# A change to a kernel

A Trainium2 kernel in raw Bass. Each change is traced through the code before it is run; then its result is given, and at the end why.

## The inputs

From the reference program:

~~~python
kernel_name = 'mk_lm_tower_d1_tok_ids512_r4_312ec1'
~~~

The reference program's inputs, by name, type and shape:

~~~text
x: int32 [128, 128]
L0_tok_pos_table: float32 [512, 128]
L0_tok_nest_table: float32 [16, 128]
L0_tok_seg_table: float32 [8, 128]
L0_tok_W: float32 [384, 128]
L0_attn_wq: float32 [128, 8, 64]
L0_attn_bq: float32 [8, 64]
L0_attn_wk: float32 [128, 8, 64]
L0_attn_bk: float32 [8, 64]
L0_attn_wv: float32 [128, 8, 64]
L0_attn_bv: float32 [8, 64]
L0_attn_wo: float32 [8, 64, 128]
L0_attn_bo: float32 [128]
L0_ffn_router_w: float32 [8, 128]
L0_ffn_router_b: float32 [8]
L0_ffn_fc1_w: float32 [8, 512, 128]
L0_ffn_fc1_b: float32 [8, 512]
L0_ffn_fc2_w: float32 [8, 128, 256]
L0_ffn_fc2_b: float32 [8, 128]
~~~

## The kernel

This version passes the check below. Parts that the changes do not touch are left out, as marked.

~~~python
import numpy as np
import concourse.bass as bass
from concourse import mybir
from concourse.alu_op_type import AluOpType as ALU
from contextlib import ExitStack
S = 128
D = 128
HEADS, HD = 8, 64
PAIRS = HEADS // 2
NEST, SEG = 16, 8
PARTS = 3
CODES = PARTS * (NEST + SEG)
EXPERTS, HID = 8, 256
D2 = D + EXPERTS
FC1 = 2 * HID
GB = 4
OB = 2 * GB
BLK = 256
PART = D + 2
ROW = 2 * PART
TOKEN, BASE, TARGET = D + 1, PART, ROW - 1
WEIGHT = (ROW - 2, D)
GOES_TO = (TARGET, TOKEN)
W1ROW = 2 * FC1 + 4
TOPK = 2
HQ = S // 2
PACK = 2 * S + 2 * HQ
LISTS = TOPK * EXPERTS
XBUFS = 8
WBUFS = 4
NEG_INF = -10000000000.0
HUGE = 3.0e38
EPS = 1e-5
LEAD = 64
SW_LEAD = 16
PER_SEQUENCE = ("project", "probsT", "mix", "scale1")
def octet_steps(octets_done):
    steps = []
    def late(*step):
        if step[1] + octets_done * (OB if step[0] in PER_SEQUENCE else 2) >= 0:
            steps.append(step)
    for k in range(OB):
        half, n = k // GB, k % GB
        steps.append(("scores", k))
        steps.append(("query", half + 1, n))
        late("scale1", k - 1)
        steps.append(("max", k))
        steps.append(("key", half + 1, n))
        if octets_done == 0 and k == 0:
            steps.extend(("value", 0, n) for n in range(GB))
            steps.append(("onehot", 2))
        if n == 0:
            steps.append(("embed", half + 2))
        elif n == 1:
            steps.append(("embed_r", half + 2))
        elif n == 2:
            steps.append(("normT", half + 2))
        elif n == 3:
            late("route_ranks", half - 2)
        late("probsT", k - 1)
        late("project", k - 2)
        steps.append(("exp", k, 0))
        late("mix", k - 1)
        if n == 0:
            steps.append(("embed_add", half + 2))
            steps.append(("stats", half + 2))
            late("route_rows", half - 3)
        elif n == 1:
            steps.append(("norm", half + 2))
            late("route_top", half - 2)
        elif n == 2:
            steps.append(("xlo", half + 2))
            late("route_choose", half - 2)
            late("route_norm", half - 1)
        elif n == 3:
            steps.append(("onehot", half + 3))
            late("route_scale", half - 1)
            late("route_weight", half - 2)
        steps.append(("scale0", k))
        if n == 0:
            steps.append(("rstd", half + 2))
            late("scatter", half - 3, 0, GB)
        elif n == 1:
            late("scatter", half - 3, GB, TOPK * GB)
        elif n == 2:
            late("route_rstd", half - 1)
        elif n == 3:
            steps.append(("residual", half + 1))
        if octets_done == 0:
            steps.extend(("pad", n) for n in ((2 * k, 2 * k + 1) if k < GB else (GB + k,)))
            steps.append(("w1_hi", k))
        if octets_done == 1:
            steps.append(("w1_lo", k))
        steps.append(("exp", k, 1))
        steps.append(("value", half + 1, n))
    return steps
FINAL = (
    ((("route_rows", -3), ("route_top", -2), ("route_choose", -2)), (("scatter", -3, 0, 4),)),
# ... lines 99 to 106 left out
def final_steps():
    steps = []
    for k in range(OB):
        steps.append(("scores", k))
        if k < GB:
            steps.append(("query", 1, k))
        steps += [("scale1", k - 1), ("max", k)]
        if k < GB:
            steps.append(("key", 1, k))
        steps += [("probsT", k - 1), ("project", k - 2), ("exp", k, 0), ("mix", k - 1)]
        steps += [*FINAL[k][0], ("scale0", k), *FINAL[k][1], ("exp", k, 1)]
        if k < GB:
            steps.append(("value", 1, k))
    steps += [("scale1", OB - 1), ("route_rows", 0), ("scatter", 0, 0, 4)]
    steps += [("probsT", OB - 1), ("project", OB - 2), ("mix", OB - 1), ("project", OB - 1)]
    steps += [(w, 1) for w in ("route_norm", "route_rstd", "route_logits", "route_top", "route_choose", "route_ranks",
                               "route_apply", "route_weight", "route_rows")]
    return steps + [("scatter", 1, 0, 4), ("scatter", 0, 4, 8), ("scatter", 1, 4, 8)]
def first_steps():
    steps = [(w, 0) for w in ("onehot", "split", "embed", "embed_add", "embed_r", "vtable", "stats", "rstd")] + [("onehot", 1)]
    steps += [("norm", 0), ("normT", 0), ("embed", 1), ("embed_add", 1), ("embed_r", 1), ("xlo", 0), ("bias", 0)]
    behind = ((("stats", 1), ("rstd", 1)), (("norm", 1), ("normT", 1)), (("xlo", 1),), (("residual", 0),))
    for n in range(PAIRS):
        steps += [(w, 0, n) for w in ("query", "key")] + [*behind[n]]
    return steps + [("vsplit", 0)]
def build(nc, a, out, codes_dram, xs, spare, nseq):
    F32, F32R, BF16, I32 = mybir.dt.float32, mybir.dt.float32r, mybir.dt.bfloat16, mybir.dt.int32
    ACT = mybir.ActivationFunctionType
    AX = mybir.AxisListType.X
# ... lines 136 to 138 left out
    NT = nseq * S
    PH = NT // BLK + EXPERTS
    R = NT + BLK
    PR = EXPERTS * (R + BLK)
    TRASH = LISTS + EXPERTS
    ctx = ExitStack()
    with ctx:
        def sb(name, shape, dt=F32):
            return ctx.enter_context(nc.sbuf_tensor(name, shape, dt))
        def sem(name):
            return ctx.enter_context(nc.semaphore(name))
        led = []
        def led_sem(name):
            s = sem(name)
            led.append(s)
            return s
        ident = sb("ident", [128, 128])
        causal = sb("causal", [128, PACK]); triangle = sb("triangle", [128, HQ])
        part_code = sb("part_code", [CODES, 1])
        part_mask = sb("part_mask", [CODES, PARTS + 1])
        small = sb("small", [CODES, 4])
# ... lines 160 to 173 left out
        onehot = [sb(f"onehot{i}", [CODES, GB * S], BF16) for i in range(2)]
        h = [sb(f"h{i}", [S, GB, D2]) for i in range(2)]
        stats = sb("stats", [S, GB, 6]); moments = sb("moments", [S, GB, 2])
# ... lines 177 to 181 left out
        kT = [sb(f"kT{i}", [128, PAIRS, GB * S]) for i in range(2)]
        v = [sb(f"v{i}", [S, GB, HEADS * HD]) for i in range(2)]
        taken = [0, 0]
        def scratch(room, parts, cols, dt=F32):
            at = taken[room]
            n = cols // 2 if dt == BF16 else cols
            taken[room] += n
            t = v[room][0:parts].rearrange("p a b -> p (a b)")[:, at:at + n]
            return t if dt == F32 else t.bitcast(dt)
# ... lines 191 to 200 left out
        masked = [sb(f"masked{i}", [S, HEADS, S]) for i in range(2)]
        v_full_t = masked[1][0:CODES].rearrange("p n k -> p (n k)")[:, 0:HEADS * HD]
        v_rest, v_part = [masked[1][0:CODES].rearrange("p n k -> p (n k)")[:, HEADS * HD:].bitcast(BF16)[:, n * HEADS * HD:(n + 1) * HEADS * HD] for n in range(2)]
        neg_max = [sb(f"neg_max{i}", [S, 2, 4]) for i in range(2)]
        probs = [sb(f"probs{i}", [S, HEADS, S]) for i in range(2)]
        sums = [sb(f"sums{i}", [S, 2, 4]) for i in range(2)]
        inv_sums = [sb(f"inv_sums{i}", [S, 2, 6]) for i in range(2)]
        masked_p = [t[:].rearrange("p n k -> p (n k)")[:, 0:2 * PACK].rearrange("p (e c) -> p e c", e=2) for t in masked]
        probs_p = [t[:].rearrange("p n k -> p (n k)")[:, 0:2 * PACK].rearrange("p (e c) -> p e c", e=2) for t in probs]
        slots = (slice(0, S), slice(S, 2 * S), slice(2 * S, 2 * S + HQ), slice(2 * S + HQ, PACK))
        probsT = sb("probsT", [S, HEADS, S])
# ... lines 212 to 252 left out
        ps = ctx.enter_context(nc.psum_tensor("ps", [128, 8, 512], F32))
        SCORES, PROBST, MIX, QUERY, KEY, VALUE = 0, 2, 4, 5, 6, 7
# ... lines 255 to 259 left out
        moments_ready = led_sem("moments_ready"); normed_ready = led_sem("normed_ready"); normT_full = led_sem("normT_full")
        xhi_ready = led_sem("xhi_ready"); xlo_ready = led_sem("xlo_ready")
        qk_full = led_sem("qk_full"); qk_ready = led_sem("qk_ready"); v_full = led_sem("v_full"); v_ready = led_sem("v_ready")
        scores_full = led_sem("scores_full"); masked_ready = led_sem("masked_ready"); max_ready = led_sem("max_ready")
        probs_ready = led_sem("probs_ready"); pTa_full = led_sem("pTa_full"); pTb_full = led_sem("pTb_full")
        pTa_ready = led_sem("pTa_ready"); pTb_ready = led_sem("pTb_ready"); mix_full = led_sem("mix_full")
        mixT_ready = led_sem("mixT_ready")
# ... lines 267 to 298 left out
        def bank_of(kind, G, opening):
            if not opening:
                return VALUE
            return {"embed": (SCORES, PROBST), "embed_r": (SCORES + 1, PROBST + 1), "normT": (VALUE, MIX)}[kind][G]
        def carry_wait(eng):
            eng.sem_inc(wait_carried, 1)
        XB, H1, H2, YB = [0, 7], [1, 3], [2, 4], [5, 6]
        @block.sync
        def _(sp):
# ... lines 308 to 328 left out
            def load_codes(G, par):
                sp.wait_ge(onehot_ready, LEAD + G - 1)
                sp.dma_start(code_rows[par][0:PARTS * NEST], codes_dram[0:1, bass.ds(G * GB * S, GB * S)].broadcast_to([PARTS * NEST, GB * S])).then_inc(codes_in[par], 16)
                sp.dma_start(code_rows[par][PARTS * NEST:CODES], codes_dram[1:2, bass.ds(G * GB * S, GB * S)].broadcast_to([PARTS * SEG, GB * S])).then_inc(codes_in[par], 16)
            def pad_pair(n):
                sp.wait_ge(s_pads, n + 1)
                es = slice(2 * (n % 4), 2 * (n % 4) + 2)
                rows = pad_rows[:].rearrange("p n r c -> p n (r c)")
                if n < 2 * 4:
                    front = xs[n // 4][0:EXPERTS * R].rearrange("(e r) c -> e r c", e=EXPERTS)[es, 0:BLK]
                    sp.dma_start(front.rearrange("n (p r) c -> p n (r c)", r=2), rows).then_inc(s_trash, 16)
                    sp.wait_ge(s_trash, 16 * (n + 1))
                else:
                    for k in range(TOPK):
                        idle = xs[k][EXPERTS * R:PR].rearrange("(n p r) c -> p n (r c)", n=EXPERTS, r=2)
                        sp.dma_start(idle[:, es], rows).then_inc(s_trash, 16)
                    sp.wait_ge(s_trash, 16 * (2 * n - 6))
                sp.sem_inc(s_pads_out, 1)
            def octet(o, steps):
                for st in steps:
                    if st == ("scores", 0) and ("onehot", 3) in steps:
                        load_codes(2 * o + 3, 1)
                    if st == ("scores", 4) and ("onehot", 4) in steps:
                        load_codes(2 * o + 4, 0)
                    if st[0] == "pad":
                        pad_pair(st[1])
                    if st[0] == "route_norm":
                        G = 2 * o + st[1]
                        sp.wait_ge(h2_ready, LEAD + GB * (G + 1))
                        for k in range(TOPK):
                            sp.wait_ge(scattered[st[1] % 2][k], SW_LEAD + 16 * GB * (o + (st[1] - st[1] % 2) // 2))
                            carry_wait(sp)
                        sp.dma_start(normed2[st[1] % 2][:, :, BASE:BASE + D], h2[st[1] % 2][:, :, 0:D]).then_inc(h2_stored[st[1] % 2], 16)
            def load_rows(k, i, j):
                sp.wait_ge(added[j], SW_LEAD + 32 * i)
                carry_wait(sp)
                first = sp.value_load(table[0:1, bass.ds(XBUFS * i + j, 1)], min_val=0, max_val=PR - BLK)
                sp.dma_start(xt[j], xs[k][bass.ds(first, BLK)].rearrange("(p r) c -> p r c", r=2)).then_inc(xt_in[j], 16)
            def load_part(i, j, part):
                if part == 0:
                    sp.wait_ge(added[j], SW_LEAD + 32 * i)
                    carry_wait(sp)
                first = sp.value_load(table[0:1, XBUFS * i + j:XBUFS * i + j + 1], min_val=0, max_val=PR - BLK)
                cols = slice(part * PART, (part + 1) * PART)
                rows = xs[1][bass.ds(first, BLK)].rearrange("(p r) c -> p r c", r=2)
                sp.dma_start(xt[j][:, :, cols], rows[:, :, cols]).then_inc((xt_in, base_in)[part][j], 16)
# ... lines 375 to 407 left out
        def _(pool):
            own = [0]
            def link(ins):
                own[0] += 1
                ins.then_inc(p_own, 1)
                pool.wait_ge(p_own, own[0])
# ... lines 414 to 416 left out
            link(pool.affine_select(out=ident[:], in_=ident[:], compare_op=ALU.not_equal, fill=1.0, base=0,
                                    pattern=[[-1, 128]], channel_multiplier=1))
            pool.tensor_scalar(centre[:], ident[:], -1.0 / D, None, ALU.add).then_inc(s_centre, 1)
            link(pool.memset(bias_o[:, D:D2], 0.0))
            link(pool.memset(triangle[:], HUGE))
            link(pool.affine_select(out=triangle[:], in_=triangle[:], compare_op=ALU.is_ge, fill=NEG_INF, base=-HQ,
                                    pattern=[[-1, HQ]], channel_multiplier=1))
            link(pool.affine_select(out=triangle[:], in_=triangle[:], compare_op=ALU.is_ge, fill=HUGE, base=-HQ,
                                    pattern=[[0, HQ]], channel_multiplier=1))
            link(pool.affine_select(out=triangle[:], in_=triangle[:], compare_op=ALU.is_ge, fill=NEG_INF, base=0,
                                    pattern=[[-1, HQ]], channel_multiplier=1))
            for t in (*probs, masked[0]):
                link(pool.memset(t[:].rearrange("p n k -> p (n k)")[:, 2 * PACK:HEADS * S], 0.0))
            link(pool.memset(causal[:], HUGE))
            for n in (1, 3, 4, 5):
                link(pool.tensor_copy(causal[:, n * HQ:(n + 1) * HQ], triangle[:]))
            link(pool.memset(ones[:], 1.0))
# ... lines 434 to 454 left out
            def step(o, st, opening=False):
                kind, i = st[0], st[1]
                if kind == "rstd":
                    G = 2 * o + i
# ... lines 459 to 464 left out
                elif kind == "route_rstd":
                    G = 2 * o + i
# ... lines 467 to 472 left out
                elif kind in ("route_scale", "route_apply"):
                    G = 2 * o + i
# ... lines 475 to 499 left out
                elif kind == "residual":
                    G = 2 * o + i
# ... lines 502 to 521 left out
                elif kind == "route_ranks":
                    G = 2 * o + i
# ... lines 524 to 581 left out
        def _(act):
# ... lines 583 to 602 left out
            def halve(n, z):
                act.wait_ge(x3T_full, LEAD + n + 1)
                act.wait_ge(h2_full, LEAD + n - 1)
                nc.scalar.copy(x3_hi[z], ps[:, XB[z], 0:BLK]).then_inc(x3hi_ready, 1)
            def weights(n, j, e):
                act.wait_ge(actT_ready, LEAD + 2 * (n - WBUFS + 1))
                carry_wait(act)
                act.dma_start(w1_now[j % WBUFS][:].bitcast(F32), w1_parts[:, bass.ds(e, 1)].bitcast(F32).rearrange("p a c -> p (a c)")).then_inc(w1_in[j % WBUFS], 16)
                act.wait_ge(y_ready, LEAD + n - XBUFS + 1)
                nc.scalar.copy(b2_now[j][:], b2_all[:, bass.ds(e * D, D)]).then_inc(b2_ready, 1)
            def block_of(n, j, experts, last=False, ahead=True):
                z = j % 2
                act.wait_ge(h1_full, LEAD + n + 1)
                act.wait_ge(actT_ready, LEAD + 2 * (n - 1))
                for f in range(2):
                    nc.scalar.activation(gate[z][:, f], ps[:, H1[z], f * BLK:(f + 1) * BLK], ACT.Silu,
                                         bias=b1_now[j % WBUFS][:, f:f + 1]).then_inc(gate_ready, 1)
                if ahead:
                    weights(n + WBUFS - 1, (j + WBUFS - 1) % XBUFS, (experts >> (3 * j)) & (EXPERTS - 1))
                if not last:
                    halve(n + 2, z)
            def step(o, st, opening=False):
# ... lines 625 to 651 left out
                elif kind == "exp":
                    b, par, half = OB * o + i, i % 2, st[2]
                    if half == 0:
                        act.wait_ge(max_ready, LEAD + b + 1)
                        act.wait_ge(pTb_full, LEAD + b - 1)
                    for n in range(4):
                        ins = nc.scalar.activation(probs_p[par][:, half, slots[n]], masked_p[par][:, half, slots[n]], ACT.Exp,
                                                   bias=neg_max[par][:, half, n:n + 1], scale=1.0, accum_out=sums[par][:, half, n:n + 1])
                    ins.then_inc(probs_ready if half else exp0_ready, 1)
                elif kind == "probsT":
                    b, gp, j = OB * o + i, (i // GB) % 2, i % GB
# ... lines 663 to 666 left out
                    nc.scalar.activation(probsT[:, 0:4], ps[:, PROBST].rearrange("p (n k) -> p n k", n=4), ACT.Identity,
                                         scale=rstd_now[gp][:, j:j + 1]).then_inc(pTa_ready, 1)
                    act.wait_ge(pTb_full, LEAD + b + 1)
                    nc.scalar.activation(probsT[:, 4:8], ps[:, PROBST + 1].rearrange("p (n k) -> p n k", n=4), ACT.Identity,
                                         scale=rstd_now[gp][:, j:j + 1]).then_inc(pTb_ready, 1)
                elif kind == "route_ranks":
                    G = 2 * o + i
                    act.wait_ge(gap_ready, LEAD + G + 1)
                    act.wait_ge(weight1_ready, LEAD + G)
                    nc.scalar.activation(gap_exp[:], gap[:], ACT.Exp).then_inc(gap_exp_ready, 1)
                elif kind == "w1_hi":
                    act.wait_ge(s_w1, 16)
# ... lines 679 to 704 left out
            def experts_of(i):
                return act.value_load(table_p[0:1, bass.ds(i, 1)], min_val=0, max_val=EXPERTS ** XBUFS - 1)
# ... lines 707 to 719 left out
        def _(dve):
            own = [0]
            def link(ins):
                own[0] += 1
                ins.then_inc(s_dve, 1)
                dve.wait_ge(s_dve, own[0])
            V = nc.vector
# ... lines 727 to 777 left out
            def invert(par, e):
                V.reciprocal(inv_sums[par][:, e, 0:4].rearrange("p (a r) -> p a r", a=2), sums[par][:, e, 0:2].unsqueeze(2).broadcast_to([S, 2, 2]))
                return V.reciprocal(inv_sums[par][:, e, 4:6], sums[par][:, e, 2:4])
            def step(o, st, opening=False, final=False):
# ... lines 782 to 791 left out
                    V.tensor_tensor(h[par][:, :, 0:D], ps[:, bank_of("embed", G, opening)].rearrange("p (j d) -> p j d", j=GB),
                                    pos_emb[:, 0:D].unsqueeze(1).broadcast_to([S, GB, D]), ALU.add).then_inc(embedded, 1)
# ... lines 794 to 797 left out
                elif kind == "stats":
# ... lines 799 to 803 left out
                    dve.wait_ge(bn_done, LEAD + G + 1)
                    carry_wait(dve)
                    for j in range(GB):
                        ins = V.bn_aggr(moments[:, j], stats[:, j])
# ... lines 808 to 821 left out
                elif kind == "xlo":
                    dve.wait_ge(xhi_ready, LEAD + G + 1)
                    V.tensor_tensor(xT_lo[par][:], ps[:, bank_of("normT", G, opening)], xT_hi[par][:].bitcast(F32), ALU.subtract).then_inc(xlo_ready, 1)
                elif kind == "scores":
                    dve.wait_ge(scores_full, LEAD + b + 1)
                    dve.wait_ge(probs_ready, LEAD + b - 1)
                    V.tensor_tensor(masked_p[par], ps[:, SCORES:SCORES + 2, 0:PACK], causal[:].unsqueeze(1).broadcast_to([S, 2, PACK]),
                                    ALU.min).then_inc(masked_ready, 1)
                elif kind == "max":
                    dve.wait_ge(masked_ready, LEAD + b + 1)
                    V.tensor_reduce(neg_max[par][:, :, 0:2], masked_p[par][:, :, 0:2 * S].rearrange("p e (a k) -> p e a k", a=2), AX, ALU.max, negate=True)
                    V.tensor_reduce(neg_max[par][:, :, 2:4], masked_p[par][:, :, 2 * S:PACK].rearrange("p e (a k) -> p e a k", a=2), AX, ALU.max,
                                    negate=True).then_inc(max_ready, 1)
                elif kind == "value":
                    j = st[2]
                    dve.wait_ge(tab_copied, 5)
                    dve.wait_ge(v_full, LEAD + GB * G + j + 1)
                    dve.wait_ge(mix_full, LEAD + GB * (G - 2) + j + 1)
                    V.tensor_tensor(v[par][:, j], ps[:, VALUE], pos_v[:], ALU.add).then_inc(v_ready, 1)
                elif kind == "scale0":
                    dve.wait_ge(exp0_ready, LEAD + b + 1)
                    dve.wait_ge(scaled0, LEAD + (OB * o if final else b - 1))
                    invert(par, 0).then_inc(inv0_ready, 1)
                    if final:
# ... lines 846 to 849 left out
                elif kind == "scale1":
                    dve.wait_ge(probs_ready, LEAD + b + 1)
                    invert(par, 1).then_inc(inv1_ready, 1)
                    dve.wait_ge(inv1_ready, LEAD + b + 1)
# ... lines 854 to 933 left out
            def raw_logits(G, par):
                dve.wait_ge(rstd2_ready, LEAD + G + 1)
                V.tensor_tensor(raw[:], h2[par][:, :, D:D2], rstd2[:].unsqueeze(2).broadcast_to([S, GB, EXPERTS]), ALU.mult).then_inc(raw_ready, 1)
            def apply_norm(o, i, par):
                for k in range(TOPK):
                    dve.wait_ge(scattered[par][k], SW_LEAD + 16 * GB * (o + (i - par) // 2))
                for j in range(GB):
                    ins = V.tensor_scalar(normed2[par][:, j, 0:D], h2[par][:, j, 0:D], moments2[:, j, 0:1], rstd2[:, j:j + 1],
                                          ALU.subtract, ALU.mult)
                ins.then_inc(normed2_ready, 1)
            def add_bias(G):
                dve.wait_ge(raw_ready, LEAD + G + 1)
                dve.wait_ge(top_at_ready, LEAD + G)
                V.tensor_tensor(logits[:], raw[:],
                                bias_r[:].unsqueeze(1).broadcast_to([S, GB, EXPERTS]), ALU.add).then_inc(logits_ready, 1)
            def group_turn(o, i):
                return o + (0 if i >= 0 else -1)
            table_steps = [0]
            def link_table(ins):
                table_steps[0] += 1
                ins.then_inc(table_own, 1)
                dve.wait_ge(table_own, LEAD + table_steps[0])
            def count_blocks():
                dve.wait_ge(ends_ready, LEAD + 1)
                link_table(V.tensor_copy(ends_f[:, :, 0:EXPERTS], ends[:].rearrange("p (k e) -> p k e", k=TOPK)))
                link_table(V.tensor_tensor(tiles_f[:], ends_f[:, :, 0:EXPERTS], region[0:1], ALU.subtract))
                link_table(V.tensor_scalar(tiles_i[:], tiles_f[:], float(BLK - 1), None, ALU.add))
                link_table(V.tensor_scalar(tiles_i[:], tiles_i[:], 8, None, ALU.logical_shift_right))
                link_table(V.tensor_copy(tiles_9[:, :, 0:EXPERTS], tiles_i[:]))
                link_table(V.scalar_tensor_tensor(origin[:], tiles_9[:], float(-BLK), ends_f[:], ALU.mult, ALU.add))
                link_table(V.tensor_tensor(apart[:], origin[:, :, 1:EXPERTS + 1], ends_f[:, :, 0:EXPERTS], ALU.subtract))
# ... lines 965 to 980 left out
            def rest(n, z):
                dve.wait_ge(x3hi_ready, LEAD + n + 1)
                V.tensor_tensor(x3_lo[z], ps[:, XB[z], 0:BLK], x3_hi[z].bitcast(F32), ALU.subtract).then_inc(x3lo_ready, 1)
            def give(k, i, j):
                dve.wait_ge(fc2_full, LEAD + XBUFS * i + j + 1)
                dve.wait_ge(added[j], SW_LEAD + 32 * i)
                dve.wait_ge(based, LEAD + XBUFS * i + j + 1)
                for r in range(2):
                    ins = V.scalar_tensor_tensor(y[j][:, r, 0:D], ps[:, YB[j % 2], r * D:(r + 1) * D], xt[j][:, r, WEIGHT[k]:WEIGHT[k] + 1],
                                                 xt[j][:, r, BASE:BASE + D], ALU.mult, ALU.add)
                ins.then_inc(y_ready, 1)
            def base(k, i, j, apart=False):
                dve.wait_ge(xt_in[j], LEAD + 16 * (i + 1))
                if apart:
                    dve.wait_ge(base_in[j], LEAD + 16)
                dve.wait_ge(b2_ready, LEAD + XBUFS * i + j + 1)
                for r in range(2):
                    ins = V.scalar_tensor_tensor(xt[j][:, r, BASE:BASE + D], b2_now[j][:], xt[j][:, r, WEIGHT[k]:WEIGHT[k] + 1],
                                                 xt[j][:, r, BASE:BASE + D], ALU.mult, ALU.add)
                ins.then_inc(based, 1)
            def block_of(n, j):
                z = j % 2
                dve.wait_ge(h2_full, LEAD + n + 1)
                dve.wait_ge(fc2_full, LEAD + n - 1)
                for f in range(2):
                    dve.wait_ge(gate_ready, LEAD + 2 * n + f + 1)
                    V.scalar_tensor_tensor(actT[z][:, f], ps[:, H2[z], f * BLK:(f + 1) * BLK], b1_now[j % WBUFS][:, 2 + f:3 + f], gate[z][:, f],
                                           ALU.add, ALU.mult).then_inc(actT_ready, 1)
# ... lines 1009 to 1051 left out
        def _(pe):
            T = nc.tensor
# ... lines 1054 to 1083 left out
            def three(dst, w_hi_, w_lo_, x_hi_, x_lo_):
                T.matmul(dst, w_hi_, x_hi_, start=True, stop=False)
                T.matmul(dst, w_hi_, x_lo_, start=False, stop=False)
                return T.matmul(dst, w_lo_, x_hi_, start=False, stop=True)
            def turned(e, n):
                bank = ps[:, PROBST + e].rearrange("p (c a q) -> p a c q", c=2, a=2)
                return bank[:, n, :, HQ:S] if n < 2 else bank[0:HQ, n - 2, :, 0:HQ]
            def step(o, st, opening=False, final=False):
                kind, i = st[0], st[1]
                G, b, par = 2 * o + i, OB * o + i, i % 2
                if kind == "embed":
                    bank = bank_of(kind, G, opening)
                    if not opening:
                        pe.wait_ge(v_ready, LEAD + GB * (G - 1))
                    pe.wait_ge(onehot_ready, LEAD + G + 1)
                    for j in range(GB):
                        ins = T.matmul(ps[:, bank, j * D:(j + 1) * D], onehot[par][:, j * S:(j + 1) * S], code_table[:, 0:D],
                                       start=True, stop=True)
                    ins.then_inc(embed_full, 1)
                elif kind == "embed_r":
                    bank = bank_of(kind, G, opening)
                    if not opening:
                        pe.wait_ge(v_ready, LEAD + GB * (G - 1) + 1)
                    for j in range(GB):
                        ins = T.matmul(ps[:, bank, j * EXPERTS:(j + 1) * EXPERTS], onehot[par][:, j * S:(j + 1) * S], code_table[:, D:D2],
                                       start=True, stop=True)
                    ins.then_inc(embed_r_full, 1)
                elif kind == "normT":
                    bank = bank_of(kind, G, opening)
                    if not opening:
                        pe.wait_ge(v_ready, LEAD + GB * (G - 1) + 2)
                    elif G == 1:
                        pe.wait_ge(s_bias_o, 1)
                    pe.wait_ge(embedded_r, LEAD + G + 1)
# ... lines 1118 to 1121 left out
                elif kind == "query":
                    pair = st[2]
                    if pair == 0:
                        pe.wait_ge(xlo_ready, LEAD + G + 1)
                        if opening:
                            pe.wait_ge(tab_copied, 5)
                    pe.wait_ge(qk_ready, LEAD + 2 * PAIRS * G + 2 * pair - 1)
                    if not opening:
                        pe.wait_ge(h2_ready, LEAD + GB * (G - 1) + pair - 2)
                    cols = slice(pair * 128, (pair + 1) * 128)
                    three(ps[:, QUERY], w_hi[:, 0, cols], w_lo[:, 0, cols], xT_hi[par][:], xT_lo[par][:]).then_inc(qk_full, 1)
                elif kind == "key":
                    pair = st[2]
                    pe.wait_ge(qk_ready, LEAD + 2 * PAIRS * G + 2 * pair)
                    cols = slice(pair * 128, (pair + 1) * 128)
                    three(ps[:, KEY], w_hi[:, 1, cols], w_lo[:, 1, cols], xT_hi[par][:], xT_lo[par][:]).then_inc(qk_full, 1)
                elif kind == "value":
                    j = st[2]
                    pe.wait_ge(v_ready, LEAD + GB * G + j)
                    if type(o) is int and G == 0:
                        if j == 0:
                            pe.wait_ge(xlo_ready, LEAD + 1)
                            pe.wait_ge(s_vtable, 1)
                    elif final:
                        if j == 1:
                            pe.wait_ge(ranks_ready, LEAD + G - 2)
                    elif j == 0:
                        pe.wait_ge(embedded, LEAD + G + 2)
                    elif j == 1:
                        pe.wait_ge(embedded_r, LEAD + G + 2)
                    elif j == 2:
                        pe.wait_ge(xlo_ready, LEAD + G + 2)
                    else:
                        pe.wait_ge(ranks_ready, LEAD + G - 2)
                    T.matmul(ps[:, VALUE], onehot[par][:, j * S:(j + 1) * S], v_table[:], start=True, stop=True).then_inc(v_full, 1)
                elif kind == "vtable":
                    pe.wait_ge(tab_copied, 2)
                    T.matmul(ps[0:CODES, QUERY], tabT_c[:, 0:CODES], w_raw[:, 2], start=True, stop=True).then_inc(tab_full, 1)
                    T.matmul(ps[:, KEY], tabT_c[:, CODES:CODES + S], w_raw[:, 2], start=True, stop=True).then_inc(tab_full, 1)
                elif kind == "scores":
                    j, gp = i % GB, (i // GB) % 2
                    if j == 0:
                        pe.wait_ge(qk_ready, LEAD + 2 * PAIRS * (2 * o + i // GB + 1))
                    pe.wait_ge(masked_ready, LEAD + b)
                    carry_wait(pe)
                    for n in range(4):
                        high, at = n < 2, j * S
                        for c in range(2):
                            for e in range(2):
                                rows, pair = slice(e * HD, (e + 1) * HD), 2 * c + n % 2
                                ins = T.matmul(ps[c * HQ:(c + 1) * HQ, SCORES + e, slots[n]], qT[gp][rows, pair, at + high * HQ:at + high * HQ + HQ],
                                               kT[gp][rows, pair, at:at + (S if high else HQ)], start=True, stop=True)
                    ins.then_inc(scores_full, 1)
                elif kind == "probsT":
                    if type(o) is int and b == 0:
# ... lines 1177 to 1203 left out
                elif kind == "project":
                    if final and i >= GB - 2:
                        pe.wait_ge(qk_ready, LEAD + 2 * OB * (o + 1))
                        pe.wait_ge(h2_ready, LEAD + b)
                    elif i < OB - 2:
# ... lines 1209 to 1214 left out
                    ins.then_inc(project_full, 1)
                elif kind == "route_ranks":
                    if final:
                        pe.wait_ge(v_ready, LEAD + min(GB * (G + 3) + 1, OB * (o + 1)))
                        pe.wait_ge(ranks_ready, LEAD + G)
                    elif i < 0:
                        pe.wait_ge(v_ready, LEAD + GB * (G + 3) + 3)
                    pe.wait_ge(chosen_ready, LEAD + TOPK * (G + 1))
                    n = TOPK * GB * EXPERTS
                    T.matmul(ps[:, VALUE, 0:n], earlier[:], chosen[:].rearrange("p k j e -> p (k j e)"), start=True, stop=True)
                    T.matmul(ps[:, VALUE, n:2 * n], ones[:], chosen[:].rearrange("p k j e -> p (k j e)"), start=True,
                             stop=True).then_inc(ranks_full, 1)
            def rows_in(n, i, j):
                z = j % 2
                pe.wait_ge(xt_in[j], LEAD + 16 * (i + 1))
                pe.wait_ge(x3lo_ready, LEAD + n - 1)
                for r in range(2):
                    ins = T.transpose(ps[:, XB[z], r * S:(r + 1) * S], xt[j][:, r, 0:D], ident[:])
                ins.then_inc(x3T_full, 1)
            def fc1(i, j, side):
                z, bank, full = j % 2, (H1, H2)[side], (h1_full, h2_full)[side]
                for f in range(2):
                    cols = slice(side * HID + f * 128, side * HID + (f + 1) * 128)
                    lows = slice(FC1 + side * HID + f * 128, FC1 + side * HID + (f + 1) * 128)
                    ins = three(ps[:, bank[z], f * BLK:(f + 1) * BLK], w1_now[j % WBUFS][:, cols], w1_now[j % WBUFS][:, lows],
                                x3_hi[z], x3_lo[z])
                ins.then_inc(full, 1)
            def fc2(n, j, e):
                z = j % 2
                pe.wait_ge(actT_ready, LEAD + 2 * (n + 1))
                pe.wait_ge(y_ready, LEAD + n - 1)
                for r in range(2):
                    for half in range(2):
                        ins = T.matmul(ps[:, YB[z], r * D:(r + 1) * D], actT[z][:, half, r * S:(r + 1) * S],
                                       w2[:, bass.ds(e * 2 * D + half * D, D)], start=(half == 0), stop=(half == 1))
                ins.then_inc(fc2_full, 1)
# ... lines 1251 to 1293 left out
def kernel(**i):
# ... lines 1295 to 1316 left out
    a = {k: nc.dram_tensor("in_" + k, v.shape, mybir.dt.from_np(v.dtype), kind="ExternalInput").ap() for k, v in laid.items()}
    tokens = nseq * S
    out = nc.dram_tensor("out_h", (tokens + (LISTS + EXPERTS) * BLK, D), mybir.dt.float32, kind="ExternalOutput").ap()
    xs = [nc.dram_tensor(f"xs{k}", (EXPERTS * (tokens + 2 * BLK) + k * (LISTS + EXPERTS) * BLK, ROW), mybir.dt.float32, kind="Internal").ap()
          for k in range(TOPK)]
    spare = nc.dram_tensor("spare", (2 * TOPK + XBUFS, D), mybir.dt.float32, kind="Internal").ap()
    codes = nc.dram_tensor("codes", (2, (nseq + 2 * OB) * S), mybir.dt.bfloat16, kind="Internal").ap()
# ... lines 1324 to 1327 left out
~~~

## The check

Each version is built for the chip and then run in the instruction-level simulator with its race detector on. The run must end, and the outputs must be finite and agree with the reference within bounds. A version can fail by a data race, a semaphore race, a deadlock, NaN or inf, wrong values, a read of memory that it has not written, or a refusal by the build. The simulator fills memory that was never written with NaN and refuses most reads of bytes that still belong to an earlier tile.

## Change 1, to the kernel above

~~~diff
--- before.py
+++ after.py
@@ -28,8 +28,7 @@
 LISTS = TOPK * EXPERTS
 XBUFS = 8
 WBUFS = 4
-NEG_INF = -10000000000.0
-HUGE = 3.0e38
+MASKED = -1.0e38
 EPS = 1e-5
 LEAD = 64
 SW_LEAD = 16
@@ -41,58 +40,50 @@
             steps.append(step)
     for k in range(OB):
         half, n = k // GB, k % GB
-        steps.append(("scores", k))
         steps.append(("query", half + 1, n))
-        late("scale1", k - 1)
-        steps.append(("max", k))
         steps.append(("key", half + 1, n))
         if octets_done == 0 and k == 0:
             steps.extend(("value", 0, n) for n in range(GB))
             steps.append(("onehot", 2))
+        steps.append(("scores", k))
+        late("scale1", k - 1)
+        steps.append(("max", k))
+        late("probsT", k - 1)
+        steps.append(("value", half + 1, n))
+        late("project", k - 2)
+        steps.append(("exp", k, 0))
         if n == 0:
-            steps.append(("embed", half + 2))
+            steps += [("embed", half + 2), ("embed_add", half + 2)]
         elif n == 1:
-            steps.append(("embed_r", half + 2))
+            steps += [("embed_r", half + 2), ("norm", half + 2)]
         elif n == 2:
             steps.append(("normT", half + 2))
+            late("route_choose", half - 2)
         elif n == 3:
             late("route_ranks", half - 2)
-        late("probsT", k - 1)
-        late("project", k - 2)
-        steps.append(("exp", k, 0))
+            steps.append(("onehot", half + 3))
+        steps += [("exp", k, 1), ("scale0", k)]
         late("mix", k - 1)
         if n == 0:
-            steps.append(("embed_add", half + 2))
-            steps.append(("stats", half + 2))
+            steps += [("stats", half + 2), ("rstd", half + 2)]
             late("route_rows", half - 3)
-        elif n == 1:
-            steps.append(("norm", half + 2))
-            late("route_top", half - 2)
-        elif n == 2:
-            steps.append(("xlo", half + 2))
-            late("route_choose", half - 2)
-            late("route_norm", half - 1)
-        elif n == 3:
-            steps.append(("onehot", half + 3))
-            late("route_scale", half - 1)
-            late("route_weight", half - 2)
-        steps.append(("scale0", k))
-        if n == 0:
-            steps.append(("rstd", half + 2))
             late("scatter", half - 3, 0, GB)
         elif n == 1:
             late("scatter", half - 3, GB, TOPK * GB)
+            late("route_top", half - 2)
         elif n == 2:
+            late("route_norm", half - 1)
             late("route_rstd", half - 1)
+            steps.append(("xlo", half + 2))
         elif n == 3:
+            late("route_scale", half - 1)
+            late("route_weight", half - 2)
             steps.append(("residual", half + 1))
         if octets_done == 0:
             steps.extend(("pad", n) for n in ((2 * k, 2 * k + 1) if k < GB else (GB + k,)))
             steps.append(("w1_hi", k))
         if octets_done == 1:
             steps.append(("w1_lo", k))
-        steps.append(("exp", k, 1))
-        steps.append(("value", half + 1, n))
     return steps
 FINAL = (
     ((("route_rows", -3), ("route_top", -2), ("route_choose", -2)), (("scatter", -3, 0, 4),)),
@@ -107,16 +98,13 @@
 def final_steps():
     steps = []
     for k in range(OB):
-        steps.append(("scores", k))
         if k < GB:
-            steps.append(("query", 1, k))
-        steps += [("scale1", k - 1), ("max", k)]
-        if k < GB:
-            steps.append(("key", 1, k))
-        steps += [("probsT", k - 1), ("project", k - 2), ("exp", k, 0), ("mix", k - 1)]
-        steps += [*FINAL[k][0], ("scale0", k), *FINAL[k][1], ("exp", k, 1)]
+            steps += [("query", 1, k), ("key", 1, k)]
+        steps += [("scores", k), ("scale1", k - 1), ("max", k), ("probsT", k - 1)]
         if k < GB:
             steps.append(("value", 1, k))
+        steps += [("project", k - 2), ("exp", k, 0), ("exp", k, 1), ("mix", k - 1)]
+        steps += [*FINAL[k][0], ("scale0", k), *FINAL[k][1]]
     steps += [("scale1", OB - 1), ("route_rows", 0), ("scatter", 0, 0, 4)]
     steps += [("probsT", OB - 1), ("project", OB - 2), ("mix", OB - 1), ("project", OB - 1)]
     steps += [(w, 1) for w in ("route_norm", "route_rstd", "route_logits", "route_top", "route_choose", "route_ranks",
@@ -153,7 +141,7 @@
             led.append(s)
             return s
         ident = sb("ident", [128, 128])
-        causal = sb("causal", [128, PACK]); triangle = sb("triangle", [128, HQ])
+        causal = sb("causal", [128, PACK], BF16); ident_b = sb("ident_b", [128, 128], BF16); triangle = sb("triangle", [128, HQ])
         part_code = sb("part_code", [CODES, 1])
         part_mask = sb("part_mask", [CODES, PARTS + 1])
         small = sb("small", [CODES, 4])
@@ -205,7 +193,6 @@
         probs = [sb(f"probs{i}", [S, HEADS, S]) for i in range(2)]
         sums = [sb(f"sums{i}", [S, 2, 4]) for i in range(2)]
         inv_sums = [sb(f"inv_sums{i}", [S, 2, 6]) for i in range(2)]
-        masked_p = [t[:].rearrange("p n k -> p (n k)")[:, 0:2 * PACK].rearrange("p (e c) -> p e c", e=2) for t in masked]
         probs_p = [t[:].rearrange("p n k -> p (n k)")[:, 0:2 * PACK].rearrange("p (e c) -> p e c", e=2) for t in probs]
         slots = (slice(0, S), slice(S, 2 * S), slice(2 * S, 2 * S + HQ), slice(2 * S + HQ, PACK))
         probsT = sb("probsT", [S, HEADS, S])
@@ -260,7 +247,7 @@
         moments_ready = led_sem("moments_ready"); normed_ready = led_sem("normed_ready"); normT_full = led_sem("normT_full")
         xhi_ready = led_sem("xhi_ready"); xlo_ready = led_sem("xlo_ready")
         qk_full = led_sem("qk_full"); qk_ready = led_sem("qk_ready"); v_full = led_sem("v_full"); v_ready = led_sem("v_ready")
-        scores_full = led_sem("scores_full"); masked_ready = led_sem("masked_ready"); max_ready = led_sem("max_ready")
+        scores_full = led_sem("scores_full"); max_ready = led_sem("max_ready")
         probs_ready = led_sem("probs_ready"); pTa_full = led_sem("pTa_full"); pTb_full = led_sem("pTb_full")
         pTa_ready = led_sem("pTa_ready"); pTb_ready = led_sem("pTb_ready"); mix_full = led_sem("mix_full")
         mixT_ready = led_sem("mixT_ready")
@@ -346,9 +333,9 @@
                 sp.sem_inc(s_pads_out, 1)
             def octet(o, steps):
                 for st in steps:
-                    if st == ("scores", 0) and ("onehot", 3) in steps:
+                    if st == ("query", 1, 0) and ("onehot", 3) in steps:
                         load_codes(2 * o + 3, 1)
-                    if st == ("scores", 4) and ("onehot", 4) in steps:
+                    if st == ("query", 2, 0) and ("onehot", 4) in steps:
                         load_codes(2 * o + 4, 0)
                     if st[0] == "pad":
                         pad_pair(st[1])
@@ -418,16 +405,17 @@
                                     pattern=[[-1, 128]], channel_multiplier=1))
             pool.tensor_scalar(centre[:], ident[:], -1.0 / D, None, ALU.add).then_inc(s_centre, 1)
             link(pool.memset(bias_o[:, D:D2], 0.0))
-            link(pool.memset(triangle[:], HUGE))
-            link(pool.affine_select(out=triangle[:], in_=triangle[:], compare_op=ALU.is_ge, fill=NEG_INF, base=-HQ,
+            link(pool.memset(triangle[:], 0.0))
+            link(pool.affine_select(out=triangle[:], in_=triangle[:], compare_op=ALU.is_ge, fill=MASKED, base=-HQ,
                                     pattern=[[-1, HQ]], channel_multiplier=1))
-            link(pool.affine_select(out=triangle[:], in_=triangle[:], compare_op=ALU.is_ge, fill=HUGE, base=-HQ,
+            link(pool.affine_select(out=triangle[:], in_=triangle[:], compare_op=ALU.is_ge, fill=0.0, base=-HQ,
                                     pattern=[[0, HQ]], channel_multiplier=1))
-            link(pool.affine_select(out=triangle[:], in_=triangle[:], compare_op=ALU.is_ge, fill=NEG_INF, base=0,
+            link(pool.affine_select(out=triangle[:], in_=triangle[:], compare_op=ALU.is_ge, fill=MASKED, base=0,
                                     pattern=[[-1, HQ]], channel_multiplier=1))
             for t in (*probs, masked[0]):
                 link(pool.memset(t[:].rearrange("p n k -> p (n k)")[:, 2 * PACK:HEADS * S], 0.0))
-            link(pool.memset(causal[:], HUGE))
+            link(pool.tensor_copy(ident_b[:], ident[:]))
+            link(pool.memset(causal[:], 0.0))
             for n in (1, 3, 4, 5):
                 link(pool.tensor_copy(causal[:, n * HQ:(n + 1) * HQ], triangle[:]))
             link(pool.memset(ones[:], 1.0))
@@ -655,7 +643,7 @@
                         act.wait_ge(max_ready, LEAD + b + 1)
                         act.wait_ge(pTb_full, LEAD + b - 1)
                     for n in range(4):
-                        ins = nc.scalar.activation(probs_p[par][:, half, slots[n]], masked_p[par][:, half, slots[n]], ACT.Exp,
+                        ins = nc.scalar.activation(probs_p[par][:, half, slots[n]], ps[:, SCORES + half, slots[n]], ACT.Exp,
                                                    bias=neg_max[par][:, half, n:n + 1], scale=1.0, accum_out=sums[par][:, half, n:n + 1])
                     ins.then_inc(probs_ready if half else exp0_ready, 1)
                 elif kind == "probsT":
@@ -822,15 +810,11 @@
                 elif kind == "xlo":
                     dve.wait_ge(xhi_ready, LEAD + G + 1)
                     V.tensor_tensor(xT_lo[par][:], ps[:, bank_of("normT", G, opening)], xT_hi[par][:].bitcast(F32), ALU.subtract).then_inc(xlo_ready, 1)
-                elif kind == "scores":
+                elif kind == "max":
                     dve.wait_ge(scores_full, LEAD + b + 1)
                     dve.wait_ge(probs_ready, LEAD + b - 1)
-                    V.tensor_tensor(masked_p[par], ps[:, SCORES:SCORES + 2, 0:PACK], causal[:].unsqueeze(1).broadcast_to([S, 2, PACK]),
-                                    ALU.min).then_inc(masked_ready, 1)
-                elif kind == "max":
-                    dve.wait_ge(masked_ready, LEAD + b + 1)
-                    V.tensor_reduce(neg_max[par][:, :, 0:2], masked_p[par][:, :, 0:2 * S].rearrange("p e (a k) -> p e a k", a=2), AX, ALU.max, negate=True)
-                    V.tensor_reduce(neg_max[par][:, :, 2:4], masked_p[par][:, :, 2 * S:PACK].rearrange("p e (a k) -> p e a k", a=2), AX, ALU.max,
+                    V.tensor_reduce(neg_max[par][:, :, 0:2], ps[:, SCORES:SCORES + 2, 0:2 * S].rearrange("p e (a k) -> p e a k", a=2), AX, ALU.max, negate=True)
+                    V.tensor_reduce(neg_max[par][:, :, 2:4], ps[:, SCORES:SCORES + 2, 2 * S:PACK].rearrange("p e (a k) -> p e a k", a=2), AX, ALU.max,
                                     negate=True).then_inc(max_ready, 1)
                 elif kind == "value":
                     j = st[2]
@@ -1094,7 +1078,7 @@
                 if kind == "embed":
                     bank = bank_of(kind, G, opening)
                     if not opening:
-                        pe.wait_ge(v_ready, LEAD + GB * (G - 1))
+                        pe.wait_ge(v_ready, LEAD + GB * (G - 1) + 1)
                     pe.wait_ge(onehot_ready, LEAD + G + 1)
                     for j in range(GB):
                         ins = T.matmul(ps[:, bank, j * D:(j + 1) * D], onehot[par][:, j * S:(j + 1) * S], code_table[:, 0:D],
@@ -1103,7 +1087,7 @@
                 elif kind == "embed_r":
                     bank = bank_of(kind, G, opening)
                     if not opening:
-                        pe.wait_ge(v_ready, LEAD + GB * (G - 1) + 1)
+                        pe.wait_ge(v_ready, LEAD + GB * (G - 1) + 2)
                     for j in range(GB):
                         ins = T.matmul(ps[:, bank, j * EXPERTS:(j + 1) * EXPERTS], onehot[par][:, j * S:(j + 1) * S], code_table[:, D:D2],
                                        start=True, stop=True)
@@ -1111,7 +1095,7 @@
                 elif kind == "normT":
                     bank = bank_of(kind, G, opening)
                     if not opening:
-                        pe.wait_ge(v_ready, LEAD + GB * (G - 1) + 2)
+                        pe.wait_ge(v_ready, LEAD + GB * (G - 1) + 3)
                     elif G == 1:
                         pe.wait_ge(s_bias_o, 1)
                     pe.wait_ge(embedded_r, LEAD + G + 1)
@@ -1143,16 +1127,18 @@
                             pe.wait_ge(xlo_ready, LEAD + 1)
                             pe.wait_ge(s_vtable, 1)
                     elif final:
-                        if j == 1:
+                        if j == 0:
+                            pe.wait_ge(ranks_ready, LEAD + G - 3)
+                        elif j == 2:
                             pe.wait_ge(ranks_ready, LEAD + G - 2)
                     elif j == 0:
+                        pe.wait_ge(ranks_ready, LEAD + G - 3)
+                    elif j == 1:
                         pe.wait_ge(embedded, LEAD + G + 2)
-                    elif j == 1:
+                    elif j == 2:
                         pe.wait_ge(embedded_r, LEAD + G + 2)
-                    elif j == 2:
+                    else:
                         pe.wait_ge(xlo_ready, LEAD + G + 2)
-                    else:
-                        pe.wait_ge(ranks_ready, LEAD + G - 2)
                     T.matmul(ps[:, VALUE], onehot[par][:, j * S:(j + 1) * S], v_table[:], start=True, stop=True).then_inc(v_full, 1)
                 elif kind == "vtable":
                     pe.wait_ge(tab_copied, 2)
@@ -1162,15 +1148,16 @@
                     j, gp = i % GB, (i // GB) % 2
                     if j == 0:
                         pe.wait_ge(qk_ready, LEAD + 2 * PAIRS * (2 * o + i // GB + 1))
-                    pe.wait_ge(masked_ready, LEAD + b)
-                    carry_wait(pe)
+                    pe.wait_ge(probs_ready, LEAD + b)
+                    for e in range(2):
+                        T.matmul(ps[:, SCORES + e, 0:PACK], ident_b[:], causal[:], start=True, stop=False, skip_group_check=True)
                     for n in range(4):
                         high, at = n < 2, j * S
                         for c in range(2):
                             for e in range(2):
                                 rows, pair = slice(e * HD, (e + 1) * HD), 2 * c + n % 2
                                 ins = T.matmul(ps[c * HQ:(c + 1) * HQ, SCORES + e, slots[n]], qT[gp][rows, pair, at + high * HQ:at + high * HQ + HQ],
-                                               kT[gp][rows, pair, at:at + (S if high else HQ)], start=True, stop=True)
+                                               kT[gp][rows, pair, at:at + (S if high else HQ)], start=False, stop=True, skip_group_check=True)
                     ins.then_inc(scores_full, 1)
                 elif kind == "probsT":
                     if type(o) is int and b == 0:
@@ -1215,10 +1202,10 @@
                     ins.then_inc(project_full, 1)
                 elif kind == "route_ranks":
                     if final:
-                        pe.wait_ge(v_ready, LEAD + min(GB * (G + 3) + 1, OB * (o + 1)))
+                        pe.wait_ge(v_ready, LEAD + min(GB * (G + 3) + 2, OB * (o + 1)))
                         pe.wait_ge(ranks_ready, LEAD + G)
                     elif i < 0:
-                        pe.wait_ge(v_ready, LEAD + GB * (G + 3) + 3)
+                        pe.wait_ge(v_ready, LEAD + GB * (G + 4))
                     pe.wait_ge(chosen_ready, LEAD + TOPK * (G + 1))
                     n = TOPK * GB * EXPERTS
                     T.matmul(ps[:, VALUE, 0:n], earlier[:], chosen[:].rearrange("p k j e -> p (k j e)"), start=True, stop=True)
~~~

### Trace

1. The hunks in order.
 - Constants: `NEG_INF` and `HUGE` go, `MASKED = -1.0e38` comes.
 - `octet_steps` and `final_steps`: query, key and value move ahead; embed, norm, exp, scale0, mix and routing steps are reordered.
 - Buffers: `causal` becomes BF16 [128, 384], `ident_b` is new at 128 BF16 columns, and the `masked_p` views go.
 - Semaphore `masked_ready` goes.
 - SP: `load_codes` is triggered by `("query", 1, 0)` and `("query", 2, 0)`.
 - Pool: the triangle is filled with 0 and MASKED, and `ident_b` is copied.
 - ACT: exp reads banks SCORES and SCORES+1.
 - DVE: the min goes, and max reads PSUM.
 - PE: the `v_ready` and `ranks_ready` counts on bank VALUE (7) shift; scores gets two mask matmuls, `start=False`, a wait on `probs_ready`, and loses `carry_wait(pe)`.

2. Does the additive mask give the same values? For p < 64 the third select masks i > p. For p >= 64 the first masks i > p - 64, and p - i is never negative in the third. The second restores 0 for p < 64. The blocks `for n in (1, 3, 4, 5)` are the second halves of slots 0 and 1 and all of slots 2 and 3, as before. The other two blocks get 0. -1e38 is finite in BF16. The identity product adds one -1e38 and zeros, with no 0 times inf. Score plus -1e38 stays finite, and the diagonal keeps every row's max ordinary, so exp gives 0. The values hold.

3. Is the accumulation right in PSUM? `ident_b` (K = 128, M = 128) times `causal` (N = 384) is 1536 bytes per bank, inside 2 KiB. `start=True` clears the bits of the whole bank and then sets them for 384 columns, in all four quadrants of each bank. The Trainium skill's PSUM page says that a matmul without `first_mm` adds where the bit is set. The 16 score matmuls cover partitions 0-63 and 64-127 over columns 0-383, each once, all with `start=False`. None clears another's bits. Row half e = 0 writes only SCORES and e = 1 only SCORES+1, so two row tiles do not share a bank. Both operands of the mask are BF16 in SBUF and the output is fp32, which is legal. `skip_group_check=True` states that the groups overlap on purpose.

4. Who writes `ident_b` and `causal` before the first read by PE? Pool writes both under `link`, which waits for completion of each. Pool's opening `rstd` step comes later on that queue. The first scores waits `qk_ready` at LEAD + 8; that follows `query`, which waits `xlo_ready`, hence the normalised group, which needs that rstd. The norm's own wait is left out; the chain rests on it, and since the version before the change passes, it is likely there. `ident_b` copies `ident` after a linked select, so the source is complete.

5. Are the SCORES banks safe across engines? At sequence b = 0 PE waits `probs_ready` LEAD + 0, and `qk_ready` covers the opening's use of the bank. Then max waits `scores_full` LEAD + 1, exp half 0 waits `max_ready` LEAD + 1, and exp half 1 increments `probs_ready`. At b = 1 PE waits LEAD + 1; at b = 9, LEAD + 9. ACT runs in order, so both halves have been read by then. DVE reads end before ACT reads start, and ACT reads before PE writes. No bank is touched by two engines at once.

6. Do the removed waits leave anything open? The DVE min carried `scores_full` b + 1 and `probs_ready` b - 1; both are now on max. The second still protects `neg_max[par]` from exp of b - 2. The same-engine wait on `masked_ready` guarded a buffer that no longer exists. `scale1` of k - 1 still precedes max k, so the `sums` order stands. The `masked` tiles keep their opening uses.

7. `carry_wait(pe)` is dropped. Is the wait still tied to the write? `wait_ge(probs_ready, ...)` is followed directly by the mask matmul to SCORES, and matmuls complete in program order. The early-loadable weights of that matmul are constant. Other PE sites such as `rows_in` and `fc2` have two waits and no carry. No consumer of `wait_carried` is printed, so a semaphore rule in the lines left out cannot be ruled out, but nothing printed needs it here.

8. Bank VALUE in the loop, with o = 1, half = 0. Value group is 3 and embed group is 4.
 - k = 0: value j = 0 waits `ranks_ready` LEAD + 0, as route_ranks has not run before this octet; embed waits `v_ready` 4*3 + 1 = 13, which value j = 0 gives.
 - k = 1: value j = 1 waits `embedded` 5, given by embed_add 4; embed_r waits 14.
 - k = 2: value j = 2 waits `embedded_r` 5; normT waits 15.
 - k = 3: value j = 3 waits `xlo_ready` 5; route_ranks has G = 0 and waits 4*(0 + 4) = 16.
 - k = 4: value group 4, j = 0 waits `ranks_ready` LEAD + 1, given by that route_ranks.

 The chain alternates exactly.

9. In octet 0 route_ranks is absent. G = 1 waits LEAD - 2 and G = 2 waits LEAD - 1, both met at once. In the final octet, value now precedes `FINAL[k]`. The old counts place route_ranks -2 at k = 1, since it waited for value 0 and value 1 waited for it. New: it waits `GB*(G+3)+2`, given by value 1, and value 2 waits for its ranks. For route_ranks -1 the min gives 8*(o + 1), all values. The rest of FINAL is left out.

10. Do the engine orders close a cycle? Scores k needs exp(k - 1, 1), which needs max(k - 1). Max k follows scale1 k - 1, which needs that same exp. Exp(k, 0) needs `pTb_full` of b - 2, issued a trip earlier. DVE embed_add at k = 0 needs PE's embed, which needs DVE's value just before it. Norm at k = 1 needs Pool's rstd listed at k = 0; normT at k = 2 needs that norm; xlo at the end of k = 2 precedes value 3. Route_choose at k = 2 precedes route_ranks at k = 3. Query at b still waits `h2_ready` b - 2, given by project b - 3 of the trip before. No cycle appears.

11. Reuse under the new order: query(half + 1, 0) runs before scores k, but scores k - 1 was the last reader of that parity of `qT` and `kT`, and precedes it on PE; completion order covers it. Onehot(half + 3) now follows value(half + 1, 3), the last reader of its parity. SP finds `("query", 1, 0)` and `("query", 2, 0)` at trips 0 and 4, where scores 0 and 4 stood.

12. No fault is established. The riskiest new access is ACT's exp reading SCORES directly while PE wants the bank for the next mask; `pe.wait_ge(probs_ready, LEAD + b)` closes it. The residual risk is in omitted waits (project, probsT, evacuations, `wait_carried`). The forecast is a pass.

Verdict before the run: it passes the check (chance of passing: 76 in 100).

### Result

The version read memory that it had not written, or went out of bounds.

~~~text
RuntimeError: Attempt to read data for sbuf tensor masked0 (id: 55) accessed memory that's partially uninitialized
~~~

## Trying a fix

The message names `masked0`, a tile of 1024 fp32 columns, as partially uninitialized; it gives neither the reader nor the address. Pool's memset over `(*probs, masked[0])` fills only columns 768 to 1023, from `2 * PACK` to `HEADS * S`. Columns 0 to 767 used to be written on all 128 partitions by DVE's `ALU.min` into `masked_p[par]`. The change deleted that write. The reader is likely a left-out later use of the tile, since attention now reads PSUM. `masked1` lost the same write; its printed opening views cover only 72 partitions. A repair can give both tiles finite contents over columns 0 to 767. Enlarging Pool's early memset could overlap left-out opening uses of `masked0`. DVE's first two `max` steps come after the same `scores_full` and `probs_ready` waits as the first mins, so filling there keeps that order.

~~~diff
--- before.py
+++ after.py
@@ -814,4 +814,6 @@
                     dve.wait_ge(scores_full, LEAD + b + 1)
                     dve.wait_ge(probs_ready, LEAD + b - 1)
+                    if type(o) is int and b < 2:
+                        V.memset(masked[par][:].rearrange("p n k -> p (n k)")[:, 0:2 * PACK], 0.0)
                     V.tensor_reduce(neg_max[par][:, :, 0:2], ps[:, SCORES:SCORES + 2, 0:2 * S].rearrange("p e (a k) -> p e a k", a=2), AX, ALU.max, negate=True)
                     V.tensor_reduce(neg_max[par][:, :, 2:4], ps[:, SCORES:SCORES + 2, 2 * S:PACK].rearrange("p e (a k) -> p e a k", a=2), AX, ALU.max,
~~~

Each tile gets its 768 columns once, at b = 0 and b = 1, on the engine and after the waits that the deleted min had. The following `max_ready` increment comes later on DVE, so subsequent users stay ordered. No space or count changes. The risks are a first octet whose `o` is not an int on DVE, a reader that precedes these steps, and a second fault behind this one, such as the dropped carry or the left-out waits. A pass is more likely than not. Chance of passing: 72 in 100.

The patched version passed the check.

The pass confirms that filling columns 0 to 767 removes the failure: the read stays, and now finds written bytes. That the reader comes after the fill is borne out by the run alone, since its lines are left out. The patched version was not run on a chip. It cures the fault and gives up no part of the change. Only `masked0` was named, so the fill of `masked1` at b = 1 was not tested alone and is not proven needed. The left-out reader remains a guess.

## Why change 1 failed

The deciding rule is the check's own: a read of memory that the version has not written can fail it. Before the change the write by `ALU.min` protected the later read, although its purpose was masking. The earlier contents were scores and the patched ones are zeros, and both pass, so the values read likely do not matter to the result. Whether such a read does harm on a chip depends on the unprinted reader; not run.

The trace in hindsight. Step 6 went wrong. It said the removed wait "guarded a buffer that no longer exists". Its closing sentence, "The `masked` tiles keep their opening uses", may hold, but it does not ask who fills `masked[0]` for a later read. Only the `masked_p` views vanished; the allocation of `masked` stays. The step listed the waits that left with the min, but not the bytes that the min had been writing.

The printed code gave a hint. `for t in (*probs, masked[0]):` still zeroes the tail of `masked[0]`, which suggests a reader of the whole tile whose head another writer supplies. No other writer of that head is printed under the name `masked[0]`. Exp still writes the same columns of each `probs` tile, so those two keep their heads.

Step 12's "No fault is established" and its pass follow from that miss. The mask arithmetic and the bank VALUE counts of steps 2, 3 and 8 do not bear on this failure, and the patched version passes with them unchanged.

To carry over. When a change deletes an instruction that wrote a buffer still allocated, check that the remaining code writes, before each later read, every partition and column that the read covers. A surviving memset of only the tail is a sign that something may still read the whole tensor.
